# A change to a kernel

A Trainium2 kernel in raw Bass. Each change is traced through the code before it is run; then its result is given, and at the end why.

## The inputs

The reference program's inputs, by name, type and shape:

~~~text
x: float32 [128, 64, 512]
adj: float32 [128, 64, 64]
L0_gnn_W1: float32 [1024, 512]
L0_gnn_b1: float32 [1024]
L0_gnn_gamma: float32 [1024]
L0_gnn_beta: float32 [1024]
L0_gnn_W2: float32 [512, 1024]
L0_gnn_b2: float32 [512]
L1_gnn_W1: float32 [512, 512]
L1_gnn_b1: float32 [512]
L1_gnn_W2: float32 [512, 512]
L1_gnn_b2: float32 [512]
L1_gnn_W3: float32 [512, 512]
L1_gnn_b3: float32 [512]
L2_gnn_Wv: float32 [512, 512]
L2_gnn_bv: float32 [512]
L2_gnn_aw: float32 [1024, 1]
L2_gnn_ab: float32 [1]
L2_gnn_Wk: float32 [3, 512, 512]
L2_gnn_bk: float32 [3, 512]
L3_gnn_W: float32 [512, 1024]
~~~

## The kernel

This version passes the check below. Parts that the changes do not touch are left out, as marked.

~~~python
from contextlib import ExitStack
import numpy as np
import concourse.bass as bass
from concourse import mybir
P = 128
SLOTS = 4
F32 = mybir.dt.float32
F32R = mybir.dt.float32r
ALU = mybir.AluOpType
ACT = mybir.ActivationFunctionType
AX_X = mybir.AxisListType.X
EPS_LN = 1e-5
EPS_ALPHA = 1e-12
EPS_DEG = 1e-6
LEAK = 0.2
def order_hyper():
    return [
        ("resid", 0), ("lin1", 0), ("mid", 0), ("lin1", 1), ("hprep_n", 0), ("midnorm", 0), ("mid", 1), ("adj0", 3),
        ("midnorm", 1), ("adj0hi", 3), ("resid", 1), ("hprep_n", 1), ("lin1", 2), ("residb", 0), ("stats_n", 0),
        ("tra", 0), ("mid", 2), ("stats_n", 1), ("resid", 2), ("norm_n", 0), ("tra", 1), ("lin1", 3), ("hprep_n", 2),
        ("midnorm", 2), ("resid", 3), ("trb", 0), ("residb", 1), ("mid", 3), ("residb", 2), ("lina", 0), ("lina", 1),
        ("tra", 2), ("hprep_n", 3), ("trb", 1), ("midnorm", 3), ("stats_n", 2), ("linb", 0), ("norm_n", 1),
# ... lines 23 to 28 left out
def order_gcn():
    return [
        ("lin0", 0), ("resid", 0), ("adj0", 3), ("resid", 1), ("lin0hi", 0), ("adj0hi", 3), ("lin0", 1),
        ("lin0hi", 1), ("adj1", 0), ("lin0", 2), ("adj1hi", 0), ("adj1", 1), ("lin0hi", 2), ("adj1hi", 1),
        ("lin0", 3), ("stats_n", 0), ("lin0hi", 3), ("adj1", 2), ("resid", 2), ("lin1", 0), ("lin1hi", 0),
        ("adj1", 3), ("adj1hi", 2), ("lin1", 1), ("resid", 3), ("adj1hi", 3), ("lin1hi", 1), ("stats_n", 1),
        ("adj2", 0), ("lin1", 2), ("stats_n", 2), ("adj2hi", 0), ("lin1hi", 2), ("adj2", 1), ("adj2hi", 1),
        ("asplit_n", 0), ("stats_n", 3), ("norm_n", 0), ("lin1", 3), ("split_n", 0), ("lin1hi", 3), ("adj2", 2),
        ("adj2hi", 2), ("lin2", 0), ("norm_n", 1), ("norm_n", 2), ("asplit_n", 1), ("asplit_n", 2), ("adj2", 3),
        ("split_n", 1), ("split_n", 2), ("adj2hi", 3), ("lin2", 1), ("norm_n", 3), ("lin2", 2), ("adj0_n", 0),
# ... lines 39 to 41 left out
def order_diffuse():
    return [
        ("tr", 3), ("lin2", 0), ("sj", 0), ("diag", 3), ("resid", 0), ("alpha", 0), ("sj", 1), ("lin2", 1),
        ("lin2", 2), ("tt", 0), ("alpha", 1), ("sj", 2), ("alpha", 2), ("stats_n", 0), ("lin2", 3), ("sj", 3),
        ("norm_n", 0), ("resid", 1), ("lin1", 0), ("tt", 1), ("resid", 2), ("adj1", 0), ("lin0", 0), ("score_n", 0),
        ("resid", 3), ("tt", 2), ("lin1", 1), ("adj1", 1), ("lin0", 1), ("stats_n", 1), ("alpha", 3), ("stats_n", 2),
        ("adj0", 0), ("norm_n", 1), ("tr_n", 0), ("lin1", 2), ("tt", 3), ("adj0", 1), ("norm_n", 2), ("tr_n", 1),
        ("diag_n", 0), ("stats_n", 3), ("score_n", 1), ("adj1", 2), ("lin0", 2), ("score_n", 2), ("lin1", 3),
        ("adj1", 3), ("adj0", 2), ("norm_n", 3), ("diag_n", 1), ("tr_n", 2), ("lin0", 3), ("diag_n", 2), ("adj0", 3),
        ("score_n", 3),
    ]
def order_mean():
    return [
        ("asplit", 0), ("resid", 0), ("wb", 0), ("asplit", 1), ("wa", 0), ("asplit", 2), ("tr", 3), ("stats_n", 0),
        ("asplit", 3), ("resid", 1), ("wb", 1), ("ag", 0), ("norm_n", 0), ("wb", 2), ("wb", 3), ("wa", 1),
        ("resid", 2), ("stats_n", 1), ("stats_n", 2), ("ag", 1), ("norm_n", 1), ("norm_n", 2), ("resid", 3),
        ("wa", 2), ("ag", 2), ("tr_n", 0), ("tr_n", 1), ("stats_n", 3), ("wa", 3), ("ag", 3), ("tr_n", 2),
        ("norm_n", 3),
    ]
ORDERS = [order_hyper(), order_gcn(), order_diffuse(), order_mean()]
RENAMED = [
    {"hprep_n": None, "binc_n": None, "hyp_n": None, "deg_n": None},
    {"asplit_n": None, "split_n": None, "adj0_n": "tr_n", "adj0hi_n": "diag_n"},
    {"score_n": None, "diag_n": None},
    {"stats_n": None, "norm_n": None, "tr_n": None},
]
LAST = [[(ren.get(name, name), t) for name, t in order if ren.get(name, name)] for order, ren in zip(ORDERS, RENAMED)]
LAST[1] = [step for name, t in LAST[1] for step in ([("score_n", t)] if name == "diag_n" else []) + [(name, t)]]
LAST[1].append(("score_n", SLOTS - 1))
LAST[0] = [step for name, t in LAST[0] for step in ([("asplit_n", t)] if name == "split_n" else []) + [(name, t)]]
SPLIT_AFTER = [
    [("lin1", 1), ("lin1", 2), ("lin1", 3)] + [(f"tr{h}", t) for h in "ab" for t in range(SLOTS)] + [("linb", 3)],
    [(f"lin{c}", t) for c in range(3) for t in range(SLOTS)],
    [(f"lin{c}", t) for c in (2, 1) for t in range(SLOTS)],
    [],
]
PLACE = [[0, 1, 2, 3], [4, 5, 0], [3, 2, 1], [4, 5]]
RAW = 4
def graph_stack(nc, x, adj, adj_t, w0a, w0b, gamma_c, b0a, beta_c, b0b, w1, b1, wv_t, bv_c, aw_c, ab, wk, bk, w3_t, out):
    rows, F = x.shape
    N = adj.shape[1]
    HID = w0a.shape[1]
    TILES = rows // P
    GROUPS = TILES // SLOTS
    KB = F // P
    assert 2 * N == P and HID == 2 * F and F == 512 and TILES % SLOTS == 0
    with ExitStack() as ctx:
        def sb(name, shape, dt=F32):
            return ctx.enter_context(nc.sbuf_tensor(name, shape, dt))
        def sem(name):
            return ctx.enter_context(nc.semaphore(name))
        def sems(prefix, names):
            return {k: sem(prefix + k) for k in names.split()}
        w_hi = sb("w_hi", [P, 6, KB, F], F32R)
        w_lo = sb("w_lo", [P, 6, KB, F], F32R)
        raw = sb("raw", [P, RAW, F])
        x_in = sb("x_in", [P, SLOTS, F])
# ... lines 99 to 113 left out
        b0b_bc = sb("b0b_bc", [P, F])
        beta_bc = sb("beta_bc", [P, F])
        b1_bc = sb("b1_bc", [P, F])
        vj_bc = sb("vj_bc", [P, F])
# ... lines 118 to 121 left out
        block_ones = sb("block_ones", [P, P], F32R)
        aw_sum = sb("aw_sum", [P, KB])
        cols = sb("cols", [P, 29])
        gamma_col, beta_col = cols[:, 0:8], cols[:, 8:16]
# ... lines 126 to 141 left out
        D_SUM, D_POS, D_ZERO, D_SAFE, D_INV, D_OUT, M_SUM, DM_SUM = range(8)
        score = sb("score", [P, 6, SLOTS])
        S_J, S_I, S_IB, S_SUM, S_EPS, S_INV = range(6)
        ps = ctx.enter_context(nc.psum_tensor("ps", [P, SLOTS, 2, F], F32))
        def edge(t):
            return wide[:, t, F:F + P]
        scratch = beta_bc[:]
        diag_hi, diag_lo = inc_t, binc_lo
        def halves(t):
            both = ps[:, t, :, :].rearrange("p a (k h n) -> p (a k) h n", h=2, n=P)
            return both[:, :, 0, :], both[:, :, 1, :]
        def blocks(ap):
            return ap.rearrange("p (k n) -> p k n", n=P)
        aw_spread, beta_spread = blocks(wide[:, 2, :]), blocks(wide[:, 3, :])
        def f32(ap):
            return ap.bitcast(F32)
# ... lines 158 to 160 left out
        s = sems("", "adj_loaded rows_loaded stats moments var_eps rstd norm relu resid split_hi split_lo "
                     "final raw_hi raw_lo raw_lo_v raw_scaled cols_loaded vec_loaded b1_loaded wv_loaded "
                     "pool_const ready spread spread_used vec_const vec_out aw_sum const_cols const_sum bk_loaded bk_sum")
        s0 = sems("l0_", "inc w_sum w_hi w_lo size binc hyp m_hi d_sum degree dm_sum "
                         "adj0 adj0_rest adj0_sum adj0_hi adj0_lo lin1 affine relu2 stats2 moments2 var_eps2 rstd2 "
                         "norm2 tra tra_hi tra_lo lina trb trb_hi trb_lo linb rowb_hi rowb_lo adjb "
                         "res_b res_beta")
# ... lines 168 to 172 left out
        def n(g, t):
            return g * SLOTS + t + 1
        def nl(layer, g, t):
            return g * SLOTS + (layer * TILES + t + 1)
        def target(layer, g, name):
            if not name.endswith("_n"):
                return layer, g
            return (layer + 1, 0) if isinstance(g, int) and g + 1 == GROUPS else (layer, g + 1)
        def first(g):
            return isinstance(g, int) and g == 0
        FULL = GROUPS - 1
        layer_blocks = [
            [(PLACE[0][u], k, w0a[k * P:(k + 1) * P, u * F:(u + 1) * F]) for u in range(2) for k in range(KB)]
            + [(PLACE[0][2 + u], k, w0b[(u * KB + k) * P:(u * KB + k + 1) * P, :]) for u in range(2) for k in range(KB)],
            [(PLACE[1][c], k, w1[c][k * P:(k + 1) * P, :]) for c in range(3) for k in range(KB)],
            [(PLACE[2][c], k, wk[c, k * P:(k + 1) * P, :]) for c in (2, 1, 0) for k in range(KB)],
            [(PLACE[3][u], k, w3_t[(u * KB + k) * P:(u * KB + k + 1) * P, :]) for u in (1, 0) for k in range(KB)],
        ]
        split_blocks = [b for blocks in layer_blocks for b in blocks]
        block_end = [sum(len(b) for b in layer_blocks[:layer + 1]) for layer in range(4)]
        BETA0 = 2 * KB
        def wait_split(eng, blocks):
            by_vector = min(blocks, block_end[0]) // 2
            eng.wait_ge(s["raw_lo"], blocks - by_vector)
            if by_vector:
                eng.wait_ge(s["raw_lo_v"], by_vector)
        def start_block(eng, b):
            if b >= RAW:
                wait_split(eng, b - RAW + 1)
            eng.dma_start(raw[:, b % RAW, :], split_blocks[b][2]).then_inc(raw_loaded[b % RAW], 16)
        def wait_block(eng, b):
            eng.wait_ge(raw_loaded[b % RAW], 16 * (b // RAW + 1))
        block = ctx.enter_context(nc.Block())
        def groups(eng, layer, body):
            body(layer, 0, ORDERS[layer])
            with eng.Fori(1, GROUPS - 1) as g:
                body(layer, g, ORDERS[layer])
            body(layer, GROUPS - 1, LAST[layer])
# ... lines 211 to 215 left out
        def _(sp):
            def load_x(layer, g, t):
                if layer > 0 or not first(g):
                    sp.wait_ge(s["resid"], nl(layer, g, t) - SLOTS)
                if layer > 0:
                    sp.wait_ge(x_stored[t], 16 * ((layer - 1) * GROUPS + 1) + 16 * g)
                src = (x_tiles if layer == 0 else out_tiles)[bass.ds(g * SLOTS + t, 1)]
                sp.dma_start(x_in[:, t, :], src.rearrange("n p f -> p (n f)")).then_inc(x_loaded[t], 16)
            def load_adj(layer, g):
                before = layer - 1 if first(g) else layer
                if before >= 0:
                    groups_before = GROUPS if first(g) else g
                    if before == 0:
                        sp.wait_ge(s0["w_sum"], groups_before)
                    else:
                        used = {1: s1["asplit_lo"], 2: s2["alpha"], 3: s3["asplit_lo"]}[before]
                        sp.wait_ge(used, groups_before * SLOTS)
                src = adj_rows if layer == 2 else adj_cols
                for h in range(2):
                    sp.dma_start(adj_in[h * N:(h + 1) * N, :, h * N:(h + 1) * N],
                                 src[h, :, bass.ds(g * SLOTS, SLOTS), :]).then_inc(s["adj_loaded"], 16)
                if layer == 3:
                    sp.wait_ge(s2["tt"] if first(g) else s3["deg"], TILES if first(g) else g * SLOTS)
                    for h in range(2):
                        sp.dma_start(wide[h * N:(h + 1) * N, :, F + h * N:F + (h + 1) * N],
                                     adj_rows[h, :, bass.ds(g * SLOTS, SLOTS), :]).then_inc(s["rows_loaded"], 16)
            def store_x(layer, g, t):
                sp.wait_ge(s["final"], nl(layer, g, t))
                sp.dma_start(out_tiles[bass.ds(g * SLOTS + t, 1)].rearrange("n p f -> p (n f)"), x_res[:, t, :]
                             ).then_inc(x_stored[t], 16)
            for a, b, v in ((0, 8, gamma_c), (8, 16, beta_c), (16, 20, bv_c), (20, 28, aw_c)):
                sp.dma_start(cols[:, a:b], v).then_inc(s["cols_loaded"], 16)
            sp.dma_start(ab_col, ab.to_broadcast([P, 1])).then_inc(s["cols_loaded"], 16)
            sp.wait_ge(s["ready"], 1)
            load_adj(0, 0)
            for t in range(SLOTS):
                load_x(0, 0, t)
            for k in range(KB):
                sp.dma_start(x_res[:, k, :], wv_t[k * P:(k + 1) * P, :]).then_inc(s["wv_loaded"], 16)
            for b in range(BETA0):
                start_block(sp, b)
            for u in range(2):
                sp.dma_start(b0a_bc[:, u, :], b0a[:, u * F:(u + 1) * F].to_broadcast([P, F])).then_inc(s["vec_loaded"], 16)
            for b in range(BETA0, block_end[0]):
                start_block(sp, b)
            sp.dma_start(b0b_bc[:], b0b.to_broadcast([P, F])).then_inc(s["vec_loaded"], 16)
            sp.dma_start(b1_bc[:], b1[2].to_broadcast([P, F])).then_inc(s["vec_loaded"], 16)
            sp.wait_ge(s["spread_used"], 1)
            for c in range(3):
                sp.dma_start(x_res[:, c, :], bk[c:c + 1, :].to_broadcast([P, F])).then_inc(s["bk_loaded"], 16)
            def body(layer, g, order):
                nxt = target(layer, g, "_n")
                if nxt[0] < 2:
                    load_adj(*nxt)
                if nxt[0] < 4:
                    for t in range(SLOTS):
                        load_x(*nxt, t)
                if nxt[0] in (2, 3):
                    load_adj(*nxt)
                for t in range(SLOTS):
                    store_x(layer, g, t)
            for layer in range(4):
                groups(sp, layer, body)
            for t in range(SLOTS):
                sp.wait_ge(x_stored[t], 16 * 4 * GROUPS)
        @block.tensor
        def _(pe):
            def product(out_ap, lhs_hi, lhs_lo, rhs_hi, rhs_lo, start=True, stop=True):
                nc.tensor.matmul(out_ap, lhs_hi, rhs_hi, start=start, stop=False)
                nc.tensor.matmul(out_ap, lhs_hi, rhs_lo, start=False, stop=False)
                return nc.tensor.matmul(out_ap, lhs_lo, rhs_hi, start=False, stop=stop)
            def linear(bank, t, place, start=True, stop=True):
                for k in range(KB):
                    last = product(ps[:, t, bank, :], col_hi[:, t, k * P:(k + 1) * P], col_lo[:, t, k * P:(k + 1) * P],
                                   w_hi[:, place, k, :], w_lo[:, place, k, :],
                                   start=start and k == 0, stop=stop and k == KB - 1)
                return last
            def mix_transposed(t):
                for k in range(KB):
                    at = ps[:, t, k // 2, (k % 2) * 2 * P:(k % 2 + 1) * 2 * P]
                    nc.tensor.matmul(at, row_hi[:, t, k * P:(k + 1) * P],
                                     adj_both[:, t, :, :].rearrange("p h n -> p (h n)"), start=True, stop=False)
                    last = nc.tensor.matmul(at[:, 0:P], row_lo[:, t, k * P:(k + 1) * P], adj_hi[:, t, :],
                                            start=False, stop=True)
                return last
            def mix(bank, t, start=True):
                return product(ps[:, t, bank, :], adj_hi[:, t, :], adj_lo[:, t, :], row_hi[:, t, :], row_lo[:, t, :],
                               start=start)
            def transposes(t, rows):
                for k in range(KB):
                    last = nc.tensor.transpose(ps[:, t, 0, k * P:(k + 1) * P], rows[:, k * P:(k + 1) * P], ident[:])
                return last
            def hyper(g, name, t, i):
                if name == "hyp":
                    pe.wait_ge(s0["binc"], i)
                    if not first(g):
                        pe.wait_ge(s["final"], i - SLOTS)
                    nc.tensor.matmul(ps[:, t, 0, 0:P + 2], inc_t[:, t, :], binc_w[:, t, :], start=True, stop=False)
                    nc.tensor.matmul(ps[:, t, 0, 0:P], inc_t[:, t, :], binc_lo[:, t, :], start=False, stop=True
                                     ).then_inc(s0["hyp"], 1)
                if name == "adj0":
                    pe.wait_ge(s0["d_sum"], i)
                    pe.wait_ge(s["split_lo"], nl(0, g, t))
                    if first(g) and t == SLOTS - 1:
                        pe.wait_ge(s["vec_out"], 2)
                    mix_transposed(t).then_inc(s0["adj0"], 1)
                if name == "lin1":
                    pe.wait_ge(s0["adj0_lo"], i)
                    if first(g):
                        wait_split(pe, BETA0)
                    linear(0, t, PLACE[0][0])
                    linear(1, t, PLACE[0][1]).then_inc(s0["lin1"], 1)
                if name in ("tra", "trb"):
                    pe.wait_ge(s0["norm2"] if name == "tra" else s0["tra_lo"], i)
                    transposes(t, wide[:, t, 0:F] if name == "tra" else wide[:, t, F:HID]).then_inc(s0[name], 1)
                if name == "lina":
                    pe.wait_ge(s0["tra_lo"], i)
                    if first(g):
                        wait_split(pe, block_end[0])
                    linear(1, t, PLACE[0][2], stop=False).then_inc(s0["lina"], 1)
                if name == "linb":
                    pe.wait_ge(s0["trb_lo"], i)
                    linear(1, t, PLACE[0][3], start=False).then_inc(s0["linb"], 1)
                if name == "adjb":
                    pe.wait_ge(s0["rowb_lo"], i)
                    mix(0, t).then_inc(s0["adjb"], 1)
            def gcn(g, name, t, i):
                c = int(name[3])
                if name == "adj0":
                    pe.wait_ge(s["split_lo"], nl(1, g, t))
                    pe.wait_ge(s1["asplit_lo"], i)
# ... lines 347 to 351 left out
                else:
                    pe.wait_ge(s1[f"adj{c}_lo"], i)
                    if c == 0 and first(g):
                        wait_split(pe, block_end[1])
                    linear(1, t, PLACE[1][c]).then_inc(s1[name], 1)
            def diffuse(g, name, t, i):
# ... lines 358 to 362 left out
                if name == "lin2":
                    pe.wait_ge(s2["tr_lo"], i)
                    pe.wait_ge(s["final"], nl(2, g, t) - SLOTS)
                    if first(g):
                        wait_split(pe, block_end[2])
                    linear(1, t, PLACE[2][2]).then_inc(s2["lin2"], 1)
                if name == "sj":
# ... lines 370 to 373 left out
                if name == "tt":
                    pe.wait_ge(s2["trans"], i)
                    nc.tensor.transpose(ps[:, t, 0, 0:P], edge(t), ident[:]).then_inc(s2["tt"], 1)
                if name == "lin1":
                    pe.wait_ge(s2["tt_lo"], i)
                    linear(0, t, PLACE[2][1], stop=False)
# ... lines 380 to 387 left out
            def mean(g, name, t, i):
# ... lines 389 to 393 left out
                if name == "wb":
                    pe.wait_ge(s3["tr_lo"], i)
                    pe.wait_ge(s["final"], nl(3, g, t) - SLOTS)
                    if first(g):
                        wait_split(pe, block_end[3])
                    linear(1, t, PLACE[3][1]).then_inc(s3["wb"], 1)
                if name == "wa":
                    linear(0, t, PLACE[3][0])
                if name == "ag":
                    pe.wait_ge(s3["row_lo"], i)
                    pe.wait_ge(s3["asplit_lo"], i)
                    mix(1, t).then_inc(s3["ag"], 1)
            WORK = [(hyper, ("hyp", "adj0", "lin1", "tra", "lina", "trb", "linb", "adjb")),
                    (gcn, ("adj0", "adj1", "adj2", "lin0", "lin1", "lin2")),
                    (diffuse, ("tr", "lin2", "sj", "tt", "lin1", "adj1", "lin0", "adj0")),
                    (mean, ("tr", "wb", "wa", "ag"))]
            def body(layer, g, order):
                for name, t in order:
                    L, G = target(layer, g, name)
                    work, names = WORK[L]
                    if name.removesuffix("_n") in names:
                        work(G, name.removesuffix("_n"), t, n(G, t))
            pe.wait_ge(s["const_cols"], 1)
            nc.tensor.matmul(ps[:, 1, 1, 0:1], ones[:], cj_tmp, start=True, stop=True).then_inc(s["const_sum"], 1)
            pe.wait_ge(s["spread"], 1)
            pe.wait_ge(s["wv_loaded"], 16 * KB)
            for h in range(2):
                for k in range(KB):
                    last = nc.tensor.matmul(ps[:, 2, h, :], aw_spread[:, h * KB + k, :], x_res[:, k, :],
                                            start=k == 0, stop=k == KB - 1)
            last.then_inc(s["spread_used"], 1)
            pe.wait_ge(s["vec_const"], 1)
            pe.wait_ge(s["vec_out"], 1)
            for t in range(SLOTS):
                hyper(0, "hyp", t, n(0, t))
            def beta_product(blocks_of_beta):
                for j in blocks_of_beta:
                    wait_block(pe, BETA0 + j)
                    nc.tensor.matmul(ps[:, 3, 1, :], beta_spread[:, j, :], raw[:, (BETA0 + j) % RAW, :],
                                     start=j == 0, stop=j == 2 * KB - 1).then_inc(s["spread_used"], 1)
            pe.wait_ge(s["spread"], 2)
            beta_product(range(KB))
            for t in range(SLOTS - 1):
                hyper(0, "adj0", t, n(0, t))
            beta_product(range(KB, 2 * KB))
            for layer in range(4):
                groups(pe, layer, body)
        @block.scalar
        def _(act):
            def relu(out_ap, in_ap):
                return nc.scalar.activation(out_ap, in_ap, ACT.Relu)
            def copy(out_ap, in_ap):
                return nc.scalar.activation(out_ap, in_ap, ACT.Copy)
            def split_weights(b):
                place, k, _ = split_blocks[b]
                if BETA0 <= b < block_end[0]:
                    act.wait_ge(s["raw_scaled"], b - BETA0 + 1)
                else:
                    wait_block(act, b)
                copy(w_hi[:, place, k, :], raw[:, b % RAW, :]).then_inc(s["raw_hi"], 1)
            def split(layer, g, t):
                act.wait_ge(s["norm"], nl(layer, g, t))
                relu(normed[:, t, :], normed[:, t, :]).then_inc(s["relu"], 1)
                act.wait_ge(s["relu"], nl(layer, g, t))
                if layer == 0 and not first(g):
                    act.wait_ge(s0["adjb"], n(g, t) - SLOTS)
                elif layer == 1 and first(g):
                    act.wait_ge(s0["adjb"], n(FULL, t))
                elif layer == 1:
                    act.wait_ge(s1["adj2"], n(g, t) - SLOTS)
                copy(row_hi[:, t, :], normed[:, t, :]).then_inc(s["split_hi"], 1)
            def hyper(g, name, t, i):
                if name == "split":
                    split(0, g, t)
                if name == "hyp":
                    act.wait_ge(s0["hyp"], i)
                    if not first(g):
                        act.wait_ge(s0["dm_sum"], g)
                    nc.scalar.activation(adj_hi[:, t, :], ps[:, t, 0, 0:P], ACT.Copy,
                                         accum_out=deg[:, M_SUM, t:t + 1]).then_inc(s0["m_hi"], 1)
                if name == "adj0":
                    act.wait_ge(s0["adj0"], i)
                    if not first(g):
                        act.wait_ge(s0["tra"], i - SLOTS)
                    copy(blocks(wide[:, t, 0:F]), halves(t)[1]).then_inc(s0["adj0_rest"], 1)
                if name == "adj0hi":
                    act.wait_ge(s0["adj0_sum"], i)
                    copy(col_hi[:, t, :], wide[:, t, 0:F]).then_inc(s0["adj0_hi"], 1)
                if name in ("tra", "trb"):
                    act.wait_ge(s0[name], i)
                    if name == "trb":
                        act.wait_ge(s0["lina"], i)
                    copy(col_hi[:, t, :], ps[:, t, 0, :]).then_inc(s0[name + "_hi"], 1)
                if name == "linb":
                    act.wait_ge(s0["linb"], i)
                    copy(row_hi[:, t, :], ps[:, t, 1, :]).then_inc(s0["rowb_hi"], 1)
                if name == "lin1":
                    act.wait_ge(s0["affine"], i)
                    relu(wide[:, t, :], wide[:, t, :]).then_inc(s0["relu2"], 1)
# ... lines 493 to 535 left out
                if name == "asplit":
                    act.wait_ge(s["adj_loaded"], 32 * (3 * GROUPS + 1) + 32 * g)
                    if first(g):
                        act.wait_ge(s2["adj0"], n(FULL, t))
                    else:
                        act.wait_ge(s3["ag"], i - SLOTS)
                    copy(adj_hi[:, t, :], adj_in[:, t, :]).then_inc(s3["asplit_hi"], 1)
            WORK = [hyper, gcn, diffuse, mean]
            def body(layer, g, order):
                last = isinstance(g, int) and g == GROUPS - 1 and layer < 3
                b = block_end[layer]
                if last:
                    if layer == 1:
                        act.wait_ge(s0["linb"], TILES)
                    if layer == 2:
                        act.wait_ge(s1["lin1"], TILES)
                    start_block(act, b)
                for name, t in order:
                    L, G = target(layer, g, name)
                    WORK[L](G, name.removesuffix("_n"), t, n(G, t))
                    if last and layer == 0 and (name, t) == ("mid", 3):
                        for c in range(2):
                            act.dma_start(b0a_bc[:, c, :], b1[c].to_broadcast([P, F])).then_inc(s["b1_loaded"], 16)
                    if last and (name, t) in SPLIT_AFTER[layer]:
                        if b + 1 < block_end[layer + 1]:
                            start_block(act, b + 1)
                        split_weights(b)
                        b += 1
            for b in range(SLOTS):
                split_weights(b)
            for t in range(SLOTS):
                hyper(0, "split", t, n(0, t))
                split_weights(SLOTS + t)
            for t in range(SLOTS):
                hyper(0, "hyp", t, n(0, t))
            for b in range(BETA0, BETA0 + KB):
                split_weights(b)
            for t in range(SLOTS - 1):
                hyper(0, "adj0", t, n(0, t))
                hyper(0, "adj0hi", t, n(0, t))
            for b in range(BETA0 + KB, block_end[0]):
                split_weights(b)
            for layer in range(4):
                groups(act, layer, body)
        @block.vector
        def _(dve):
            V = nc.vector
            def lo_of(out_ap, full, hi):
                return V.tensor_tensor(out_ap, full, f32(hi), ALU.subtract)
            def carry_wait():
                V.memset(consts[:, 3:4], 0.0)
            def statistics(layer, g, t):
                dve.wait_ge(x_loaded[t], 16 * (layer * GROUPS + 1) + 16 * g)
                V.bn_stats(stats[:, t, 0:6], x_in[:, t, :]).then_inc(s["stats"], 1)
                dve.wait_ge(s["stats"], nl(layer, g, t))
                carry_wait()
                V.bn_aggr(moments[:, t, :], stats[:, t, 0:6]).then_inc(s["moments"], 1)
            def normalise(layer, g, t):
                dve.wait_ge(s["rstd"], nl(layer, g, t))
                i = n(g, t)
                if layer == 0 and not first(g):
                    dve.wait_ge(s["resid"], i - SLOTS)
                if layer == 1 and first(g):
                    dve.wait_ge(s["resid"], n(FULL, t))
                if layer == 1 and not first(g) or layer == 2 and first(g):
                    dve.wait_ge(s["split_lo"], nl(layer, g, t) - SLOTS)
                if layer == 2 and not first(g):
                    dve.wait_ge(s2["tr"], i - SLOTS)
                if layer == 3:
# ... lines 605 to 607 left out
            def hyper(g, name, t, i):
# ... lines 609 to 612 left out
                if name == "hprep":
# ... lines 614 to 616 left out
                    V.tensor_scalar(inc_t[:, t, :], adj_in[:, t, :], 0.0, 0.0, ALU.not_equal, ALU.add,
                                    accum_out=size[:, 0, t:t + 1]).then_inc(s0["inc"], 1)
                if name == "hprep" and t == SLOTS - 1:
                    if not first(g):
                        dve.wait_ge(s0["hyp"], g * SLOTS)
# ... lines 622 to 667 left out
                if name in ("tra", "trb"):
                    dve.wait_ge(s0[name + "_hi"], i)
                    lo_of(col_lo[:, t, :], ps[:, t, 0, :], col_hi[:, t, :]).then_inc(s0[name + "_lo"], 1)
                if name == "lin1":
                    dve.wait_ge(s0["lin1"], i)
                    if first(g):
                        dve.wait_ge(s["vec_loaded"], 64)
# ... lines 675 to 690 left out
                if name == "residb":
                    dve.wait_ge(s0["res_b"], i)
                    dve.wait_ge(s0["dm_sum"], g + 1)
                    V.scalar_tensor_tensor(x_res[:, t, :], beta_bc[:], deg[:, DM_SUM, t:t + 1], x_res[:, t, :],
                                           ALU.mult, ALU.add).then_inc(s0["res_beta"], 1)
                if name == "linb":
# ... lines 697 to 703 left out
            def gcn(g, name, t, i):
# ... lines 705 to 708 left out
                if name in ("adj0", "adj1", "adj2"):
                    dve.wait_ge(s1[name + "_rest"], i)
                    V.tensor_tensor(blocks(wide[:, t, F:HID]), halves(t)[0], blocks(wide[:, t, F:HID]), ALU.add).then_inc(s1[name + "_sum"], 1)
                if name in ("lin0", "lin1"):
                    c = int(name[3])
                    dve.wait_ge(s1[name], i)
                    if c == 0 and first(g):
                        dve.wait_ge(s["b1_loaded"], 32)
                        dve.wait_ge(s0["trb"], n(FULL, t))
# ... lines 718 to 790 left out
            def mean(g, name, t, i):
# ... lines 792 to 802 left out
                if name == "asplit":
                    dve.wait_ge(s["rows_loaded"], 32 * (g + 1))
                    V.reduce_sum(deg[:, D_SUM, t:t + 1], edge(t), AX_X).then_inc(s3["deg"], 1)
                if name == "asplit" and t == SLOTS - 1:
                    dve.wait_ge(s3["deg"], i)
                    V.tensor_scalar_max(deg[:, D_SAFE, :], deg[:, D_SUM, :], EPS_DEG).then_inc(s3["deg_max"], 1)
                    dve.wait_ge(s3["deg_max"], g + 1)
                    V.reciprocal(deg[:, D_OUT, :], deg[:, D_SAFE, :]).then_inc(s3["deg_inv"], 1)
                if name == "ag":
                    dve.wait_ge(s3["ag"], i)
                    dve.wait_ge(s3["deg_inv"], g + 1)
                    V.tensor_scalar(wide[:, t, 0:F], ps[:, t, 1, :], deg[:, D_OUT, t:t + 1], None, ALU.mult
                                    ).then_inc(s3["scaled"], 1)
                    dve.wait_ge(s3["scaled"], i)
                    V.tensor_tensor(wide[:, t, 0:F], ps[:, t, 0, :], wide[:, t, 0:F], ALU.add).then_inc(s3["summed"], 1)
                    dve.wait_ge(s3["summed"], i)
                    dve.wait_ge(s["resid"], nl(3, g, t))
                    V.scalar_tensor_tensor(x_res[:, t, :], wide[:, t, 0:F], 0.0, x_res[:, t, :], ALU.max, ALU.add
                                           ).then_inc(s["final"], 1)
            WORK = [hyper, gcn, diffuse, mean]
            def body(layer, g, order):
                for name, t in order:
                    L, G = target(layer, g, name)
                    WORK[L](G, name.removesuffix("_n"), t, n(G, t))
            def split_weights(b):
                place, k, _ = split_blocks[b]
                dve.wait_ge(s["raw_hi"], b + 1)
                lo_of(w_lo[:, place, k, :], raw[:, b % RAW, :], w_hi[:, place, k, :]).then_inc(s["raw_lo_v"], 1)
            dve.wait_ge(s["ready"], 1)
            V.tensor_copy(block_ones[:], wide[:, 0, F:F + P])
            dve.wait_ge(s["cols_loaded"], 16 * 5)
            V.tensor_tensor(aw_sum[:], aw_col[:, 0:KB], aw_col[:, KB:2 * KB], ALU.add).then_inc(s["aw_sum"], 1)
            dve.wait_ge(s["aw_sum"], 1)
            V.scalar_tensor_tensor(aw_sum[:], aw_sum[:], 1.0, bv_col, ALU.mult, ALU.mult, accum_out=cj_tmp
                                   ).then_inc(s["const_cols"], 1)
            def spread_blocks(vector, spread):
                for j in range(2 * KB):
                    last = V.tensor_scalar(spread[:, j, :], ones[:], vector[:, j:j + 1], None, ALU.mult)
                last.then_inc(s["spread"], 1)
            spread_blocks(aw_col, aw_spread)
            spread_blocks(beta_col, beta_spread)
            dve.wait_ge(s["const_sum"], 1)
            V.tensor_tensor(c_bias, ps[:, 1, 1, 0:1], ab_col, ALU.add).then_inc(s["vec_const"], 1)
            for t in range(SLOTS):
                hyper(0, "hprep", t, n(0, t))
# ... lines 848 to 855 left out
            hyper(0, "norm", 2, n(0, 2))
            split_weights(1)
            hyper(0, "norm", 3, n(0, 3))
            split_weights(3)
            dve.wait_ge(s["spread_used"], 1)
            V.tensor_copy(vj_bc[:], ps[:, 2, 0, :])
            V.tensor_copy(vi_bc[:], ps[:, 2, 1, :]).then_inc(s["vec_out"], 1)
            split_weights(5)
            for t in range(SLOTS):
                hyper(0, "hyp", t, n(0, t))
            split_weights(7)
            hyper(0, "deg", 0, n(0, 0))
            def scale_blocks(blocks_of_gamma):
                for j in blocks_of_gamma:
                    b = BETA0 + j
                    dve.wait_ge(s["spread_used"], j + 2)
                    V.tensor_scalar(raw[:, b % RAW, :], raw[:, b % RAW, :], gamma_col[:, j:j + 1], None, ALU.mult
                                    ).then_inc(s["raw_scaled"], 1)
                    if j % KB == KB - 2:
                        split_weights(b - 1)
                split_weights(b)
            scale_blocks(range(KB))
            for t in range(SLOTS - 1):
                hyper(0, "adj0", t, n(0, t))
                hyper(0, "adj0hi", t, n(0, t))
            scale_blocks(range(KB, 2 * KB))
            V.tensor_copy(beta_bc[:], ps[:, 3, 1, :]).then_inc(s["vec_out"], 1)
            for layer in range(4):
                groups(dve, layer, body)
        @block.gpsimd
        def _(pool):
            Q = nc.gpsimd
            def lo_of(out_ap, full, hi):
                return Q.tensor_tensor(out_ap, full, f32(hi), ALU.subtract)
            def split_weights(b):
                place, k, _ = split_blocks[b]
                pool.wait_ge(s["raw_hi"], b + 1)
                lo_of(w_lo[:, place, k, :], raw[:, b % RAW, :], w_hi[:, place, k, :]).then_inc(s["raw_lo"], 1)
            def reciprocal_deviation(layer, g, t):
                pool.wait_ge(s["moments"], nl(layer, g, t))
                if layer > 0 or not first(g):
                    pool.wait_ge(s["norm"], nl(layer, g, t) - SLOTS)
                Q.tensor_tensor(var_eps[:, t:t + 1], moments[:, t, 1:2], eps_ln[:], ALU.add
                                ).then_inc(s["var_eps"], 1)
                pool.wait_ge(s["var_eps"], nl(layer, g, t))
                Q.tensor_tensor(rstd[:, t:t + 1], var_eps[:, t:t + 1], half_neg, ALU.pow).then_inc(s["rstd"], 1)
            def split(layer, g, t):
                pool.wait_ge(s["split_hi"], nl(layer, g, t))
                lo_of(row_lo[:, t, :], normed[:, t, :], row_hi[:, t, :]).then_inc(s["split_lo"], 1)
            def stored(layer, g, t):
                if layer > 0 or not first(g):
                    pool.wait_ge(x_stored[t], 16 * layer * GROUPS + 16 * g)
            def hyper(g, name, t, i):
                if name == "stats":
                    reciprocal_deviation(0, g, t)
                if name == "split":
                    split(0, g, t)
                if name == "mid":
                    pool.wait_ge(s0["moments2"], i)
                    Q.tensor_tensor(var_eps2[:, t:t + 1], moments2[:, t, 1:2], eps_ln[:], ALU.add
                                    ).then_inc(s0["var_eps2"], 1)
                    pool.wait_ge(s0["var_eps2"], i)
                    Q.tensor_tensor(rstd2[:, t:t + 1], var_eps2[:, t:t + 1], half_neg, ALU.pow).then_inc(s0["rstd2"], 1)
                if name == "resid":
                    stored(0, g, t)
                    if first(g) and t == 0:
                        pool.wait_ge(s["vec_loaded"], 64)
                    pool.wait_ge(s["relu"], i)
                    Q.tensor_tensor(x_res[:, t, :], x_in[:, t, :], normed[:, t, :], ALU.add).then_inc(s["resid"], 1)
                    pool.wait_ge(s["resid"], i)
                    Q.tensor_tensor(x_res[:, t, :], x_res[:, t, :], b0b_bc[:], ALU.add).then_inc(s0["res_b"], 1)
# ... lines 927 to 941 left out
            def diffuse(g, name, t, i):
                if name == "stats":
                    reciprocal_deviation(2, g, t)
                if name == "resid":
                    stored(2, g, t)
                    pool.wait_ge(s["norm"], nl(2, g, t))
                    Q.tensor_tensor(x_res[:, t, :], x_in[:, t, :], ones[:, 0:1].to_broadcast([P, F]), ALU.mult).then_inc(s["resid"], 1)
            def mean(g, name, t, i):
                if name == "stats":
                    reciprocal_deviation(3, g, t)
                if name == "resid":
                    stored(3, g, t)
                    pool.wait_ge(s["norm"], nl(3, g, t))
                    Q.tensor_tensor(x_res[:, t, :], x_in[:, t, :], ones[:, 0:1].to_broadcast([P, F]), ALU.mult).then_inc(s["resid"], 1)
                if name == "asplit":
                    pool.wait_ge(s3["asplit_hi"], i)
                    lo_of(adj_lo[:, t, :], adj_in[:, t, :], adj_hi[:, t, :]).then_inc(s3["asplit_lo"], 1)
            WORK = [hyper, gcn, diffuse, mean]
            def body(layer, g, order):
                last = isinstance(g, int) and g == GROUPS - 1 and layer < 3
                b = block_end[layer]
                for name, t in order:
                    L, G = target(layer, g, name)
                    WORK[L](G, name.removesuffix("_n"), t, n(G, t))
                    if last and (name, t) in SPLIT_AFTER[layer]:
                        split_weights(b)
                        b += 1
            Q.memset(adj_in[:], 0.0)
            Q.memset(ones[:], 1.0)
            Q.memset(eps_ln[:], EPS_LN)
            Q.memset(ident[:], 0.0)
            Q.memset(wide[:, 0, F:F + P], 0.0)
            Q.memset(half_neg, -0.5).then_inc(s["pool_const"], 1)
            pool.wait_ge(s["pool_const"], 1)
            for h in range(2):
                Q.memset(wide[h * N:(h + 1) * N, 0, F + h * N:F + (h + 1) * N], 1.0).then_inc(s["pool_const"], 1)
            pool.wait_ge(s["pool_const"], 3)
            Q.affine_select(out=ident[:], in_=ident[:], compare_op=ALU.not_equal, fill=1.0, base=0,
                            pattern=[[-1, P]], channel_multiplier=1).then_inc(s["ready"], 1)
            split_weights(0)
            split_weights(2)
            for t in range(SLOTS):
                hyper(0, "stats", t, n(0, t))
            for t in range(SLOTS):
                hyper(0, "split", t, n(0, t))
                if t < 2:
                    split_weights(SLOTS + 2 * t)
            for b in range(BETA0, block_end[0], 2):
                split_weights(b)
            pool.wait_ge(s["bk_loaded"], 48)
            Q.tensor_tensor(bk_bc[:], x_res[:, 0, :], x_res[:, 1, :], ALU.add).then_inc(s["bk_sum"], 1)
            pool.wait_ge(s["bk_sum"], 1)
            Q.tensor_tensor(bk_bc[:], bk_bc[:], x_res[:, 2, :], ALU.add).then_inc(s["bk_sum"], 1)
            for layer in range(4):
                groups(pool, layer, body)
def kernel(x, adj, L0_gnn_W1, L0_gnn_b1, L0_gnn_gamma, L0_gnn_beta, L0_gnn_W2, L0_gnn_b2, L1_gnn_W1, L1_gnn_b1,
           L1_gnn_W2, L1_gnn_b2, L1_gnn_W3, L1_gnn_b3, L2_gnn_Wv, L2_gnn_bv, L2_gnn_aw, L2_gnn_ab, L2_gnn_Wk,
           L2_gnn_bk, L3_gnn_W):
    import concourse.bacc as bacc
    from concourse.bass_utils import run_bass_kernel_spmd
    def a(v):
        return np.ascontiguousarray(v)
    def row(v):
        return a(np.asarray(v).reshape(1, -1))
    def columns(v):
        return a(np.asarray(v).reshape(-1, P).T)
    x = np.asarray(x)
    arrays = {
        "x": a(x.reshape(-1, x.shape[-1])),
# ... lines 1011 to 1021 left out
    ins = {k: nc.dram_tensor(k, v.shape, mybir.dt.from_np(v.dtype), kind="ExternalInput").ap() for k, v in arrays.items()}
    out = nc.dram_tensor("out", arrays["x"].shape, F32, kind="ExternalOutput").ap()
# ... lines 1024 to 1029 left out
~~~

## The check

Each version is built for the chip and then run in the instruction-level simulator with its race detector on. The run must end, and the outputs must be finite and agree with the reference within bounds. A version can fail by a data race, a semaphore race, a deadlock, NaN or inf, wrong values, a read of memory that it has not written, or a refusal by the build. The simulator fills memory that was never written with NaN and refuses most reads of bytes that still belong to an earlier tile.

## Change 1, to the kernel above

~~~diff
--- before.py
+++ after.py
@@ -75,6 +75,7 @@
     [(f"lin{c}", t) for c in (2, 1) for t in range(SLOTS)],
     [],
 ]
+BETA_AFTER = [("lin1", 0), ("lin1", 1)]
 PLACE = [[0, 1, 2, 3], [4, 5, 0], [3, 2, 1], [4, 5]]
 RAW = 4
 def graph_stack(nc, x, adj, adj_t, w0a, w0b, gamma_c, b0a, beta_c, b0b, w1, b1, wv_t, bv_c, aw_c, ab, wk, bk, w3_t, out):
@@ -256,13 +257,13 @@
                 start_block(sp, b)
             for u in range(2):
                 sp.dma_start(b0a_bc[:, u, :], b0a[:, u * F:(u + 1) * F].to_broadcast([P, F])).then_inc(s["vec_loaded"], 16)
-            for b in range(BETA0, block_end[0]):
-                start_block(sp, b)
             sp.dma_start(b0b_bc[:], b0b.to_broadcast([P, F])).then_inc(s["vec_loaded"], 16)
             sp.dma_start(b1_bc[:], b1[2].to_broadcast([P, F])).then_inc(s["vec_loaded"], 16)
             sp.wait_ge(s["spread_used"], 1)
             for c in range(3):
                 sp.dma_start(x_res[:, c, :], bk[c:c + 1, :].to_broadcast([P, F])).then_inc(s["bk_loaded"], 16)
+            for b in range(BETA0, block_end[0]):
+                start_block(sp, b)
             def body(layer, g, order):
                 nxt = target(layer, g, "_n")
                 if nxt[0] < 2:
@@ -316,13 +317,13 @@
                 if name == "adj0":
                     pe.wait_ge(s0["d_sum"], i)
                     pe.wait_ge(s["split_lo"], nl(0, g, t))
-                    if first(g) and t == SLOTS - 1:
-                        pe.wait_ge(s["vec_out"], 2)
                     mix_transposed(t).then_inc(s0["adj0"], 1)
                 if name == "lin1":
                     pe.wait_ge(s0["adj0_lo"], i)
                     if first(g):
                         wait_split(pe, BETA0)
+                    if first(g) and t == SLOTS - 1:
+                        pe.wait_ge(s["vec_out"], 2)
                     linear(0, t, PLACE[0][0])
                     linear(1, t, PLACE[0][1]).then_inc(s0["lin1"], 1)
                 if name in ("tra", "trb"):
@@ -413,6 +414,10 @@
                     work, names = WORK[L]
                     if name.removesuffix("_n") in names:
                         work(G, name.removesuffix("_n"), t, n(G, t))
+                    if layer == 0 and first(g) and (name, t) in BETA_AFTER:
+                        if t == 0:
+                            pe.wait_ge(s["spread"], 2)
+                        beta_product(range(t * KB, (t + 1) * KB))
             pe.wait_ge(s["const_cols"], 1)
             nc.tensor.matmul(ps[:, 1, 1, 0:1], ones[:], cj_tmp, start=True, stop=True).then_inc(s["const_sum"], 1)
             pe.wait_ge(s["spread"], 1)
@@ -431,11 +436,8 @@
                     wait_block(pe, BETA0 + j)
                     nc.tensor.matmul(ps[:, 3, 1, :], beta_spread[:, j, :], raw[:, (BETA0 + j) % RAW, :],
                                      start=j == 0, stop=j == 2 * KB - 1).then_inc(s["spread_used"], 1)
-            pe.wait_ge(s["spread"], 2)
-            beta_product(range(KB))
             for t in range(SLOTS - 1):
                 hyper(0, "adj0", t, n(0, t))
-            beta_product(range(KB, 2 * KB))
             for layer in range(4):
                 groups(pe, layer, body)
         @block.scalar
@@ -553,6 +555,9 @@
                 for name, t in order:
                     L, G = target(layer, g, name)
                     WORK[L](G, name.removesuffix("_n"), t, n(G, t))
+                    if layer == 0 and first(g) and (name, t) in BETA_AFTER:
+                        for j in range(t * KB, (t + 1) * KB):
+                            split_weights(BETA0 + j)
                     if last and layer == 0 and (name, t) == ("mid", 3):
                         for c in range(2):
                             act.dma_start(b0a_bc[:, c, :], b1[c].to_broadcast([P, F])).then_inc(s["b1_loaded"], 16)
@@ -568,13 +573,9 @@
                 split_weights(SLOTS + t)
             for t in range(SLOTS):
                 hyper(0, "hyp", t, n(0, t))
-            for b in range(BETA0, BETA0 + KB):
-                split_weights(b)
             for t in range(SLOTS - 1):
                 hyper(0, "adj0", t, n(0, t))
                 hyper(0, "adj0hi", t, n(0, t))
-            for b in range(BETA0 + KB, block_end[0]):
-                split_weights(b)
             for layer in range(4):
                 groups(act, layer, body)
         @block.vector
@@ -824,6 +825,10 @@
                 for name, t in order:
                     L, G = target(layer, g, name)
                     WORK[L](G, name.removesuffix("_n"), t, n(G, t))
+                    if layer == 0 and first(g) and (name, t) in BETA_AFTER:
+                        scale_blocks(range(t * KB, (t + 1) * KB))
+                        if t == 1:
+                            V.tensor_copy(beta_bc[:], ps[:, 3, 1, :]).then_inc(s["vec_out"], 1)
             def split_weights(b):
                 place, k, _ = split_blocks[b]
                 dve.wait_ge(s["raw_hi"], b + 1)
@@ -874,12 +879,9 @@
                     if j % KB == KB - 2:
                         split_weights(b - 1)
                 split_weights(b)
-            scale_blocks(range(KB))
             for t in range(SLOTS - 1):
                 hyper(0, "adj0", t, n(0, t))
                 hyper(0, "adj0hi", t, n(0, t))
-            scale_blocks(range(KB, 2 * KB))
-            V.tensor_copy(beta_bc[:], ps[:, 3, 1, :]).then_inc(s["vec_out"], 1)
             for layer in range(4):
                 groups(dve, layer, body)
         @block.gpsimd
@@ -963,6 +965,9 @@
                 for name, t in order:
                     L, G = target(layer, g, name)
                     WORK[L](G, name.removesuffix("_n"), t, n(G, t))
+                    if layer == 0 and first(g) and (name, t) in BETA_AFTER:
+                        for j in range(t * KB, (t + 1) * KB, 2):
+                            split_weights(BETA0 + j)
                     if last and (name, t) in SPLIT_AFTER[layer]:
                         split_weights(b)
                         b += 1
@@ -986,8 +991,6 @@
                 hyper(0, "split", t, n(0, t))
                 if t < 2:
                     split_weights(SLOTS + 2 * t)
-            for b in range(BETA0, block_end[0], 2):
-                split_weights(b)
             pool.wait_ge(s["bk_loaded"], 48)
             Q.tensor_tensor(bk_bc[:], x_res[:, 0, :], x_res[:, 1, :], ALU.add).then_inc(s["bk_sum"], 1)
             pool.wait_ge(s["bk_sum"], 1)
~~~

### Trace

**Step 1. The diff, hunk by hunk.**
- `BETA_AFTER = [("lin1", 0), ("lin1", 1)]`: a new constant naming two steps of `order_hyper`.
- SP: the loads of blocks 8..15 into `raw` move behind the `b0b_bc`, `b1_bc` and `bk` loads, and behind `sp.wait_ge(s["spread_used"], 1)`.
- PE `hyper`: the wait `vec_out >= 2` leaves `adj0` of slot 3 and goes to `lin1` of slot 3.
- PE `body`: `beta_product` (PSUM `ps[:, 3, 1, :]`, lhs `beta_spread` = `wide[:, 3, :]`, rhs `raw`) now runs after `lin1` 0 and `lin1` 1. The two prologue calls go, with the `spread >= 2` wait.
- ACT: `split_weights(8..15)` moves to the same two places.
- DVE: `scale_blocks` and the copy `ps[:, 3, 1, :]` to `beta_bc` move likewise.
- Pool: splits of blocks 8, 10 after `lin1` 0 and 12, 14 after `lin1` 1.

**Step 2. Names.** `body` on PE and DVE uses `beta_product` and `scale_blocks`, which are defined further down in the same function. Both are bound before `groups(...)` calls `body`, so the closures resolve. `first(g)` is true only for the integer 0, so the extra work is traced once per engine.

**Step 3. Can SP hang on the ring of `raw`?** Block 8 needs `wait_split(5)`: `by_vector` = min(5, 16)//2 = 2, so `raw_lo >= 3` and `raw_lo_v >= 2`. Pool splits 0, 2, 4, 6 and DVE splits 1, 3, 5, 7 in their prologues, which supplies 4 and 4. Block 11 needs `wait_split(8)`, 4 and 4, also met. Block 12 needs `wait_split(9)`: `raw_lo >= 5`, which is Pool's split of block 8 in the body. Block 15 needs `wait_split(12)`: 6 and 6, that is blocks 8, 10 and 9, 11. SP stalls in its prologue until `lin1` 0 has run on the others.

What do they need from SP until then? Pool waits `bk_loaded >= 48` and `vec_loaded >= 64`; both sets of four and three DMAs are issued ahead of the beta loads now. DVE's `lin1` waits `vec_loaded >= 64`, also issued. `hprep_n` 0 needs the next adjacency, but it stands behind `lin1` 1 in the order. No cycle shows in the printed lines.

**Step 4. The chain of the first four beta blocks.** PE: `lin1` 0, `spread >= 2` (two `then_inc(s["spread"], 1)` in DVE's prologue), then j = 0..3, each raising `spread_used` from 1 to 5. DVE: waits 2, 3, 4, then at j = 2 `split_weights(9)` needs `raw_hi >= 10`; ACT makes 9 and 10 from `raw_scaled >= 1` and `>= 2`, which j = 0 and 1 gave. Then j = 3, and `split_weights(11)` needs `raw_hi >= 12`, from `raw_scaled >= 4`. Pool's 8 and 10 need `raw_hi` 9 and 11. All are met. The second half repeats this with j = 4..7 and `spread_used` up to 9. The ring closes.

**Step 5. Is `beta_spread` still whole when read?** It fills `wide[:, 3, :]`. ACT's `adj0` for slot 3 writes `wide[:, 3, 0:F]` only after `s0["adj0"] >= 4`, and PE raises that after both products in its own order. `lin1` 0 and 1 concern slots 0 and 1. Closed for the printed lines.

**Step 6. Is bank `ps[:, 3, 1, :]` free during the products?** `hyp` of slot 3 uses `ps[:, 3, 0, 0:P + 2]`, the other bank. `lin1` 1, between the two halves of the open group, writes `ps[:, 1, 0..1, :]`. A `first_mm` clears only its own bank's bits, so the sum survives this far.

**Step 7. What protects the sum until DVE has read it?** The reader is `V.tensor_copy(beta_bc[:], ps[:, 3, 1, :]).then_inc(s["vec_out"], 1)`, after `lin1` 1 on DVE. The next writer of that bank on PE must be found. `order_hyper` runs `("lin1", 1), ("hprep_n", 0), ("midnorm", 0), ("mid", 1), ("adj0", 3)`. Of these only `adj0` 3 is in PE's name list. It calls `mix_transposed(3)`, with `at = ps[:, t, k // 2, ...]`: k = 0, 1 write bank 0, k = 2, 3 write all 512 columns of `ps[:, 3, 1, :]`, with `start=True`.

Its waits are now `d_sum >= 4` and `split_lo >= 4` only. `split_lo` reaches 4 in Pool's prologue. The lines incrementing `d_sum` are left out, but could it be a late signal? The DVE steps between its copy and its own `adj0` 3 are `hprep_n`, which targets group 1, and `midnorm` and `mid` for slots 0 and 1. `deg` for group 0 is called in the prologue, and `hyp` for all four slots as well; order names for them carry `_n`, hence group 1. So `d_sum` does not order the copy.

**Step 8. Timing at that point.** PE issues the matmul of j = 7, raising `spread_used` to 9, and proceeds at once to `adj0` 3. DVE only then may pass `spread_used >= 9`, scale block 15, wait for `raw_hi >= 16` from ACT, run `split_weights(15)`, and copy. PE needs eight matmuls at most to reach and finish both banks. Nothing makes PE wait for the copy: the new `vec_out >= 2` sits in `lin1` 3, which follows `adj0` 3. Could `lin1` 3 have been the first writer? No, since it comes much later in the order (`("lin1", 3)` after `("tra", 1)`).

So the PE write and the DVE read of one bank are unordered. The Trainium skill's page on PSUM says a TensorE write and a VectorE read on one bank and quadrant at once raise a collision that the hardware does not arbitrate. Even without overlap in time, `beta_bc` would receive `adj0` data, which `residb` then multiplies in.

**Step 9. The remaining places.** `raw` refills by layer 1 on ACT wait on `wait_split` counts of 13 and up, so they remain behind the splits. `lina` waits `wait_split(pe, 16)`, 8 and 8, reachable. `residb` reads `beta_bc` after the copy in DVE's order. The left-out lines 848 to 855 and 675 to 690 could hold other DVE work, but no PE wait.

**Step 10. Weighing.** The ring and the chains close without a deadlock. The one fault is that the wait protecting `ps[:, 3, 1, :]` was moved past its first overwriter. It exists on every schedule, and the race detector should meet it before values are compared. Wrong values would be the consequence if it were missed. The forecast is a data race on bank 1 of slot 3.

Verdict before the run: it fails with a data race (chance of passing: 3 in 100).

### Result

The version failed with a data race.

~~~text
PsumBankConflict: PSUM bank conflict (core 0): DVE READ(ps) and the earlier PE WRITE(ps) both use PSUM bank 7, partitions 0-31, and nothing orders them: the earlier instruction is PE instruction #105 and engine DVE is only synchronized with PE instructions through #97.
Prior Instruction I-847 :  PE Matmult out=[dt.float32@ps_set+3840:[[4096, 128], [1, 128]]] in=[dt.float32r@adj_both_set+768:[[1024, 128], [1, 128]], dt.float32r@row_lo_set+1920:[[2048, 128], [1, 128]]] start_tensor_calc=False stop_tensor_calc=True tile_size=(128, 128) tile_position=(0, 0)  update:S[l0_adj0]++1
Current Instruction I-5085 : DVE TensorCopy out=[dt.float32@beta_bc_set:[[512, 128], [1, 512]]] in=[dt.float32@ps_set+3584:[[4096, 128], [1, 512]]]  update:S[vec_out]++1
~~~

## Trying a fix

Steps 7 and 8 already found this. Bank 7 is `ps[:, 3, 1, :]`; the prior `Matmult`, updating `l0_adj0`, is `mix_transposed(3)`, and DVE's `TensorCopy` into `beta_bc` is ordered only through PE #97, not #105. The wait `vec_out >= 2` must precede that product again, in `adj0`.

~~~diff
--- before.py
+++ after.py
@@ -318,4 +318,6 @@
                     pe.wait_ge(s0["d_sum"], i)
                     pe.wait_ge(s["split_lo"], nl(0, g, t))
+                    if first(g) and t == SLOTS - 1:
+                        pe.wait_ge(s["vec_out"], 2)
                     mix_transposed(t).then_inc(s0["adj0"], 1)
                 if name == "lin1":
@@ -323,6 +325,4 @@
                     if first(g):
                         wait_split(pe, BETA0)
-                    if first(g) and t == SLOTS - 1:
-                        pe.wait_ge(s["vec_out"], 2)
                     linear(0, t, PLACE[0][0])
                     linear(1, t, PLACE[0][1]).then_inc(s0["lin1"], 1)
~~~

PE now holds `adj0` 3 until DVE's copy has completed. The new risk is a deadlock, but the copy needs only `spread_used` 9 and `raw_hi` 16, both produced from work after `lin1` 1 and before `adj0` 3 on PE and ACT. SP's last beta load needs splits 8 to 11, which follow `lin1` 0. The beta work stays moved. The left-out DVE and ACT lines leave a small doubt about a hidden fault. Chance of passing: 90 in 100.

The patched version passed the check.

The run confirms that the waits, loads and beta work in this order end with values in bounds; the patched version was not run on a chip. The patch cures the fault: PE waits for the increment of the copy itself. It gives up what was the hazard: `mix_transposed(3)` running before that copy has completed. The beta work stays moved, and `lin1` 3 needs no wait of its own, since it follows `adj0` 3 on PE.

## Why change 1 failed

The deciding rule, from the message and the Trainium skill's PSUM page, is that a TensorE write and a VectorE read of one bank and quadrant need an order. Before the change, `vec_out >= 2` ahead of slot 3's `mix_transposed(t)` supplied it. A chip could be harmed in two ways (not run): if the two accesses meet in time, the page gives a collision error and mostly wrong reads, and if the write comes first, `adj0` data goes into `beta_bc`.

The trace in hindsight. Step 7 decided it, by seeking the next PE writer of `ps[:, 3, 1, :]` after the sum and finding `adj0` 3 with the `vec_out` wait gone. Step 8's "eight matmuls at most" fits #97 to #105. One slip in step 7 changes nothing: of the five entries it quotes, `lin1` 1 is in PE's name list too, but it runs before the last four beta products and writes slot 1. Step 7's close, "So `d_sum` does not order the copy", rested on left-out lines, since the increments of `d_sum` are not printed; the message settles it, because it finds nothing that orders the two. Steps 3 and 4, on SP stalling at block 12 and on the chain of the beta blocks, are borne out by the patched version, which keeps those moves and ends. The trace named no second fault, and the run of the patched version showed none.

To carry over. When work on a PSUM bank is moved later in an engine's order together with the wait that guards its read-out, walk that engine's order from the last product to the first following write of the same bank, and check that a wait on the reader's increment, or another wait that can pass only after the read has completed, stands before that write.
